# A change to a kernel

A Trainium2 kernel in Tile. Each change is traced through the code before it is run; then its result is given, and at the end why.

## The inputs

From the reference program:

~~~python
kernel_name = 'mk_adj_resnorm_d4_adj_64_5ce835'
~~~

The reference program's inputs, by name, type and shape:

~~~text
x: float32 [3327, 64]
adj: float32 [3327, 3327]
L0_gnn_t: float32 [1]
L1_gnn_att_W: float32 [128, 1]
L1_gnn_att_b: float32 [1]
L2_gnn_W: float32 [2, 128, 64]
L3_gnn_weight: float32 [64, 64]
L3_gnn_bias: float32 [64]
~~~

## The kernel

This version passes the check below. Parts that the changes do not touch are left out, as marked.

~~~python
from contextlib import ExitStack
import numpy as np
import concourse.bass as bass
import concourse.tile as tile
from concourse import mybir
from concourse.masks import make_identity
from concourse._compat import with_exitstack
F32 = mybir.dt.float32
BF16 = mybir.dt.bfloat16
I16 = mybir.dt.int16
I32 = mybir.dt.int32
AF = mybir.ActivationFunctionType
ALU = mybir.AluOpType
AX = mybir.AxisListType
PSUM = bass.MemoryType.PSUM
P = 128
N = 3327
NB = 26
NP = NB * P
D = 64
CW = 416
HALF = NP // 2
NBH = NB // 2
def slot(jb):
    return 2 * (jb % NBH) + jb // NBH
CPH = HALF // CW
QW = NP // 4
CPQ = QW // CW
EARLY = 4
LATE = 2
UNDER_WAY = 4
LN_EPS = 1e-5
MIN_NORM = 1e-15
ATANH_MAX = float(np.float32(1.0 - 1e-7))
MAX_NORM = 1.0 - 0.004
# ... lines 36 to 47 left out
AHEAD = 3
STEP = float(2**7)
# ... lines 50 to 63 left out
):
    nc = tc.nc
    const = ctx.enter_context(tc.tile_pool(name="const", bufs=1))
    small = ctx.enter_context(tc.tile_pool(name="small", bufs=2))
    xpool = ctx.enter_context(tc.tile_pool(name="xpool", bufs=2))
    early = ctx.enter_context(tc.tile_pool(name="early", bufs=1))
# ... lines 70 to 75 left out
    ident = const.tile([P, P], F32, name="ident")
    make_identity(nc, ident)
    lj = const.tile([P, NB, D], F32, name="lj")
# ... lines 79 to 87 left out
    ones = const.tile([P, 1], F32, name="ones")
# ... lines 89 to 99 left out
    warm = const.tile([P, 1], F32, name="warm_r")
    nc.scalar.activation(warm, ones, AF.Sqrt)
    kept = {}
    for jb in range(NB - 1, NB - EARLY - 1, -1):
        kept[jb] = early.tile([P, NP], F32, name=f"kept_{jb}")
# ... lines 105 to 108 left out
    w2_dg = const.tile([P, 4, P], F32, name="w2_dg")
    both_m = const.tile([P, 2 * P], F32, name="both_m")
    w3_dg = both_m[:, P:]
# ... lines 112 to 116 left out
    with nc.allow_non_contiguous_dma(reason="two short columns"):
        for h in range(2):
            rows = slice(h * D, (h + 1) * D)
# ... lines 120 to 131 left out
    tri_f = const.tile([P, P], F32, name="tri_f")
# ... lines 133 to 141 left out
    center = both_m[:, :P]
    nc.vector.memset(center, 0.0)
    for h in range(2):
        rows = slice(h * D, (h + 1) * D)
# ... lines 146 to 150 left out
    all_m = const.tile([P, P + 2], F32, name="all_m")
    nc.vector.tensor_copy(all_m[:, :P], ident)
    nc.vector.tensor_copy(all_m[:, P:], ident[:, D - 1 :: D])
    for h in range(2):
        rows, last = slice(h * D, (h + 1) * D), slice((h + 1) * D - 1, (h + 1) * D)
        nc.vector.tensor_scalar(all_m[rows, last], ident[rows, last], -1.0, None, ALU.add)
    but_last = const.tile([P, 2], F32, name="but_last")
# ... lines 158 to 160 left out
    tri = const.tile([P, P], BF16, name="tri")
    rest = const.tile([P, P], BF16, name="rest")
    def block(pool, jb, **kw):
        at = pool.tile([P, NP], F32, **kw)
        nc.sync.dma_start(at, adjT[jb * P : (jb + 1) * P, :])
        return at
    fours = [(g, min(4, NBH - g)) for g in range(0, NBH, 4)]
    threes = [(g, min(3, NBH - g)) for g in range(0, NBH, 3)]
    def bc(v, width=D):
        return v.unsqueeze(2).to_broadcast([P, NB, width])
    def stat(tag):
        return small.tile([P, NB], F32, tag=tag, name=tag)
    def dot(nat, a, b, tag):
        prod = nat.tile([P, NB, D], F32, tag="prod", name=f"prod_{tag}")
# ... lines 175 to 179 left out
        nc.vector.tensor_reduce(r, prod, axis=AX.X, op=ALU.add)
        return r
    def rsqrt(v, tag, w=NB):
        r0 = stat(f"{tag}_r0")[:, :w]
# ... lines 184 to 192 left out
    def layernorm(nat, h, xn):
        mean = stat("ln_mean")
        nc.vector.tensor_reduce(mean, h, axis=AX.X, op=ALU.add)
        nc.vector.tensor_scalar(mean, mean, 1.0 / D, None, ALU.mult)
        nc.vector.tensor_tensor(h, h, bc(mean), ALU.subtract)
        var = dot(nat, h, h, "ln_var")
        nc.vector.tensor_scalar(var, var, 1.0 / D, LN_EPS, ALU.mult, ALU.add)
        nc.vector.tensor_tensor(xn, h, bc(rsqrt(var, "ln")), ALU.mult)
    def to_columns(ps, src, width, dst, name):
        for g in range(0, NB, 4):
            n = min(4, NB - g)
            pt = ps.tile([P, 4 * P], F32, tag="pt", name=f"pt_{name}_{g}")
            for c in range(n):
                nc.tensor.transpose(pt[:width, c * P : (c + 1) * P], src[:, slot(g + c), :], ident)
            copy = nc.vector.tensor_copy if (g // 4) % 2 else nc.scalar.copy
            copy(dst[:width, g * P : (g + n) * P], pt[:width, : n * P])
    def by_half(v):
        return v.rearrange("p (n h) d -> p n h d", h=2)
    def stack_columns(ps, src, dst, name):
        pairs = by_half(src)
        for g in range(0, NBH, 4):
            n = min(4, NBH - g)
            pt = ps.tile([P, 4 * P], F32, tag="pt", name=f"pt_{name}_{g}")
            for c in range(n):
                nc.tensor.transpose(
                    pt[:, c * P : (c + 1) * P],
                    pairs[:, g + c].rearrange("p h d -> p (h d)"),
                    ident,
                )
            copy = nc.vector.tensor_copy if (g // 4) % 2 else nc.scalar.copy
            copy(dst[:, g * P : (g + n) * P], pt[:, : n * P])
    def to_rows(ps, src, width, name):
        per = 512 // width
        for g, n in ((0, 7), (7, 6), (13, 7), (20, 6)):
            pt = ps.tile([P, per, width], F32, tag="pr", name=f"pr_{name}_{g}")
            for c in range(n):
                nc.tensor.transpose(
                    pt[:, c, :], src[:width, (g + c) * P : (g + c + 1) * P], ident[:width, :width]
                )
            yield g, n, pt[:, :n, :]
    def layer_3_constants():
        nc.gpsimd.tensor_copy(tri, tri_f)
        nc.gpsimd.tensor_scalar(rest, tri_f, -1.0, -STEP, ALU.mult, ALU.add)
        nc.gpsimd.tensor_scalar(w3_dg, w3_dg, float(2**27), None, ALU.mult)
    def centred_weights(ps):
        pw = ps.tile([P, P], F32, name="pw_3")
# ... lines 239 to 245 stand in the diff
        l3m = None
        in_order = ctx.enter_context(ExitStack())
        in_order.enter_context(tc.manual_schedule(engines={mybir.EngineType.PE}))
        steps = [(h, jb) for h in range(2) for jb in range(NB - 1, -1, -1)]
        mask, ws = {}, {}
        def masks(q):
            nonlocal l3m
            if l3m is None:
                more_ctx.close()
                l3m = ctx.enter_context(
                    tc.tile_pool(name="l3m", bufs=AHEAD + 3, reuse_waits="tile")
# ... lines 257 to 260 left out
            half = slice(h * HALF, (h + 1) * HALF)
            if jb in kept:
                at = kept[jb][:, half]
            else:
                at = l3w.tile([P, HALF], F32, tag="ah", bufs=4, name=f"ah_{h}_{jb}")
                nc.sync.dma_start(at, adjT[jb * P : (jb + 1) * P, half])
            mask[q] = l3m.tile([P, HALF], BF16, tag="mask", name=f"mask_{h}_{jb}")
            nc.vector.tensor_scalar(mask[q], at, 0.0, None, ALU.not_equal)
        groups = fours
        def to_stack(ps, src, dst, g, n, copy, name):
            pt = ps.tile([P, 4 * P], F32, tag="pt", name=f"pt_{name}_{g}")
            for c in range(n):
                nc.tensor.transpose(
                    pt[:, c * P : (c + 1) * P],
                    by_half(src)[:, g + c].rearrange("p h d -> p (h d)"), ident,
                )
            copy(dst[:, g * P : (g + n) * P], pt[:, : n * P])
        def node_products(ps, hT, w, g, n, name):
            pt = ps.tile([P, 4, 2, D], F32, tag="pn", name=f"pn_{name}_{g}")
# ... lines 280 to 287 left out
        l3c = ctx.enter_context(
            tc.tile_pool(name="l3c", bufs=1, space=PSUM, side="right", reuse_waits="tile")
# ... lines 290 to 297 left out
        with tc.tile_pool(name="l2p", bufs=2, space=PSUM, reuse_waits="tile") as l2p:
            for k in range(2):
                hw = lj
                nxt = cols.tile([P, HALF], F32, tag="hT", name=f"hT_{k + 1}")
                begun = set()
                def turned(i):
                    to_stack(l2p, x2, hT, *groups[i], nc.scalar.copy, "x2")
                groups = fours if k else threes
                def top(i, copy=nc.vector.tensor_copy):
                    g, n = groups[i]
                    pn = node_products(l2p, hT, w2_dg[:, 2 * k, :], g, n, f"l2_{k}")
                    copy(by_half(hw)[:, g : g + n], pn)
                def bottom(c):
                    nc.tensor.matmul(
                        acc[c], w2_dg[:, 2 * k + 1, :], hT[:, c * CW : (c + 1) * CW],
                        start=c not in begun, stop=False, skip_group_check=True,
                    )
                    begun.add(c)
                def add(c, jb, last=False):
                    for h in range(2):
                        o = h * HALF + c * CW
                        nc.tensor.matmul(
                            acc[c][h * D : (h + 1) * D, :], hw[:, slot(jb), :],
                            blocks[jb][:, o : o + CW], start=c not in begun, stop=last,
# ... lines 322 to 324 left out
                stay = list(kept)
                if k:
                    stay.sort(key=lambda jb: jb >= NB - EARLY)
                n_end = 3 if k else 2
                stay, end = stay[:-n_end], stay[-n_end:]
                others = [jb for jb in range(NB) if jb not in kept and jb not in ready]
                share = -(-len(others) // len(stay))
                order = list(ready)
                if k:
                    order, others, share = order + others[:5], others[5:], 3
# ... lines 335 to 341 stand in the diff
                    turned(2)
                    top(1)
                    for c in range(CPH):
                        add(c, order[0])
                    turned(3)
                    top(2)
                    turned(4)
                    top(3)
                    for c in range(CPH):
                        add(c, order[1])
                    top(4)
                    for c in range(CPH):
                        bottom(c)
# ... lines 355 to 361 stand in the diff
                    top(1)
                    bottom(2)
                    for c in range(CPH - 1):
                        add(c, order[0])
                    top(2)
                    bottom(CPH - 1)
                    add(CPH - 1, order[0])
                    top(3)
                    order = order[1:]
                seen, held = {}, {}
                for i, jb in enumerate(order):
                    if jb not in blocks:
                        if len(seen) % (UNDER_WAY + 2) < 2 and (k == 0 or len(seen) < 2):
                            blocks[jb] = held[jb] = block(more, jb, tag="bt", name=f"bt_l2_{k}_{jb}")
                        else:
                            blocks[jb] = block(strm, jb, tag="at", name=f"at_l2_{k}_{jb}")
# ... lines 378 to 383 stand in the diff
                def chunk_end(c):
                    for jb in end:
                        add(c, jb, jb == end[-1])
                    nc.scalar.activation(nxt[:, c * CW : (c + 1) * CW], acc[c], AF.Tanh)
                if k:
                    break
                for c in range(CPH):
                    chunk_end(c)
                last = sorted(list(seen)[-UNDER_WAY - 2 :], key=lambda jb: jb not in held)
                ready = {jb: seen[jb] for jb in last}
                hT = nxt
        def count(c, mat, q, start):
            for e in range(2):
                of = slice((2 * c + e) * CW, (2 * c + e + 1) * CW)
                nc.tensor.matmul(
                    cnt[c][:, e, :], mat, mask[q][:, of], start=start,
                    stop=(mat is tri), skip_group_check=True,
                )
        def read(c, q, vector):
# ... lines 403 to 405 left out
            w = l3w.tile(
                [P, 2, CW], BF16, tag=f"w{c}", bufs=LEAD + GROUP + 2, name=f"w_{h}_{jb}_{c}"
# ... lines 408 to 413 left out
        def advance(c, q):
            if q + 1 >= len(steps):
                return
            first = steps[q + 1][1] == NB - 1
# ... lines 418 to 426 left out
        kept = {jb: at for jb, at in kept.items() if jb >= NB - EARLY}
        l3n = ctx.enter_context(tc.tile_pool(name="l3n", bufs=1, reuse_waits="tile"))
        hid = l3n.tile([P, NB, D], F32, name="hid")
        sq = l3n.tile([P, NB, D], F32, name="sq")
        var = stat("l_var")
# ... lines 432 to 434 left out
        l3w = ctx.enter_context(tc.tile_pool(name="l3w", bufs=2, reuse_waits="tile"))
# ... lines 436 to 438 left out
        both = {}
        def slots(i):
            g, n = parts[i]
            return slice(2 * g, 2 * (g + n))
# ... lines 443 to 449 left out
            pt = l3t.tile([P, 4, 2 * P], F32, tag="both", name=f"both_{i}")
# ... lines 451 to 458 left out
        def squares(i):
            nc.scalar.activation(halves(sq[:, slots(i)]), both[i][0], AF.Square, scale=0.125)
        def sums(i):
            nc.vector.tensor_reduce(var[:, slots(i)], sq[:, slots(i)], axis=AX.X, op=ALU.add)
        def roots(sl):
            v, y, t, p = (t[:, sl] for t in (var, y_all, e_all, p_all))
            tt, stt = nc.vector.tensor_tensor, nc.vector.scalar_tensor_tensor
# ... lines 466 to 492 left out
        def rest_of(i):
            sl = slots(i)
            nc.vector.tensor_tensor(rr[:, sl], rr[:, sl], s12[:, sl, 0, :], ALU.subtract)
        def other_parts(i):
            sl = slots(i)
            nc.scalar.copy(s12[:, sl, 1, :], rr[:, sl])
            nc.gpsimd.tensor_tensor(s3[:, sl], rr[:, sl], s12[:, sl, 1, :], ALU.subtract)
        with tc.tile_pool(name="l3t", bufs=2, space=PSUM, reuse_waits="tile") as l3t:
# ... lines 501 to 549 left out
        l3a = ctx.enter_context(
            tc.tile_pool(name="l3a", bufs=2, space=PSUM, reuse_waits="tile")
# ... lines 552 to 555 left out
        def products(q, c):
            h, jb = steps[q]
            first, last = jb == NB - 1, jb == 0
# ... lines 559 to 602 left out
        def store(queue, h, hh, s):
            o = h * HALF
            last = min(s.stop, (N - o) // P)
# ... lines 606 to 634 left out
        def last_out(h, accT):
# ... lines 636 to 655 left out
            rows = N - h * HALF - (NBH - 1) * P
            for s, queue in zip(parts, (nc.sync, nc.scalar, nc.sync)):
# ... lines 658 to 660 left out
                if store(queue, h, hh, s):
                    nc.scalar.dma_start(out[N - rows :], hh[:rows, NBH - 1])
# ... lines 663 to 683 left out
                    products(p, c)
                if q < len(steps):
                    advance(c, q)
                if turn:
                    next(first_out)
            if first_out is not None and not turn:
                next(first_out, None)
        last_out(1, sums_out(1))
# ... lines 692 to 699 stand in the diff
        )
        vq = l1.tile([P, 3, NB], F32, name="vq")
        rq = l1.tile([P, 2, NB], F32, name="rq")
        r2 = l1.tile([P, 2, NB], F32, name="r2")
        flag = l1.tile([1, 1], I32, name="flag")
        xc = xpool.tile([P, NB, D], F32, tag="x", name="xc")
        vec, sca = nc.vector.tensor_tensor, nc.vector.tensor_scalar
        stt = nc.vector.scalar_tensor_tensor
        with tc.tile_pool(name="l1a", bufs=1) as l1a, tc.tile_pool(
            name="l1ap", bufs=1, space=PSUM
        ) as l1ap:
# ... lines 711 to 713 left out
            xT = l1a.tile([P, HALF], F32, name="xT_0")
            idle = l1ap.tile([P, 4 * P], F32, name="idle")
            for _ in range(3):
                nc.tensor.matmul(idle, ident, center_4, start=True, stop=True)
            pw = l1ap.tile([P, 4], F32, name="pw")
            attw_c = l1a.tile([P, 4], F32, name="attw_c")
            halves = (slice(0, None, 2), slice(1, None, 2))
            for h in halves:
                nc.vector.tensor_reduce(sums[:, h], x0[:, h, :], axis=AX.X, op=ALU.add)
            for h in halves:
                stt(
                    xc[:, h, :], sums[:, h].unsqueeze(2).to_broadcast([P, NBH, D]), -1.0 / D,
                    x0[:, h, :], op0=ALU.mult, op1=ALU.add,
                )
            for h, c in zip(halves, (x0, xc)):
                nc.gpsimd.tensor_tensor(
                    lj[:, h, : D - 1], c[:, h, : D - 1],
                    c[:, h, D - 1 : D].to_broadcast([P, NBH, D - 1]), ALU.subtract,
                )
            pr = l1ap.tile([P, NBH, 2, 2], F32, name="pr")
            turned = []
            for i, g in enumerate(range(0, NBH, 4)):
                n = min(4, NBH - g)
                pt = l1ap.tile([P, 4 * P], F32, tag="pt", bufs=4, name=f"pt_x_{g}")
# ... lines 738 to 757 left out
            nc.vector.tensor_reduce(lows, low, axis=AX.X, op=ALU.add)
            root = l1a.tile([P, 2, NB], F32, name="root")
            n_low = l1ap.tile([1, 1], F32, name="n_low")
            for i, (g, n) in enumerate(turned):
                if i == 3:
                    nc.tensor.matmul(n_low, lows, ones, start=True, stop=True)
# ... lines 764 to 768 left out
                if i in (0, 3):
                    w = 2 if i else 4
                    nc.tensor.matmul(
                        idle[:, : w * P], ident, center_4[:, :w], start=True, stop=True
                    )
            nc.scalar.activation(root, vq[:, :2], AF.Sqrt)
            nc.scalar.activation(warm, ones, AF.Sigmoid)
            nc.vector.reciprocal(root, root)
            t = l1a.tile([P, 2, NB], F32, name="t")
            vec(t, vq[:, :2], root, ALU.mult)
            nc.vector.tensor_copy(flag, n_low)
            vec(t, t, root, ALU.mult)
            stt(r2, t, -3.0, root, op0=ALU.add, op1=ALU.mult)
            prs = pr.rearrange("p n h t -> p (n h) t")
            stt(lf, prs[:, :, 0], -0.5 * LOG_NORM, r2[:, 0], op0=ALU.mult, op1=ALU.mult)
            stt(rb, prs[:, :, 1], -0.5 * LOG_NORM, r2[:, 0], op0=ALU.mult, op1=ALU.mult)
            nc.vector.reciprocal(rq, vq[:, 1:])
            sca(rb, rb, attb_sb, None, ALU.add)
            sca(s, r2[:, 1], -0.45, None, ALU.mult)
            vec(g1, vq[:, 2], rq[:, 0], ALU.mult)
            vec(ga, vq[:, 1], rq[:, 1], ALU.mult)
            stt(inv_s, vq[:, 1], -0.5 / 0.9, r2[:, 1], op0=ALU.mult, op1=ALU.mult)
            sca(aa, g1, -1.0, 1.0, ALU.mult, ALU.add)
# ... lines 792 to 798 stand in the diff
                name="n1c", bufs=1, space=PSUM, reuse_waits="tile"
            ) as n1c, ExitStack() as pairs:
                first_ps = ExitStack()
# ... lines 802 to 808 stand in the diff
                lfT = n1.tile([NB, P], F32, name="lfT")
                lf_rows = dram.tile([NB, P], F32, name="lf_rows")
                xv = n1.tile([P, NB, D], F32, name="xv")
                lbh = lb.rearrange("p (h k) -> p h k", h=2)
                TW = [P, 2, CW]
                order = [
                    b + NBH * h
                    for g in (range(12, 8, -1), range(8, 4, -1), range(4, 0, -1), (0,))
# ... lines 817 to 819 left out
                def load(cp, jb):
                    of = slice(cp * 2 * CW, (cp + 1) * 2 * CW)
                    if jb in kept:
                        return kept[jb].rearrange("p (h k) -> p h k", h=2)[:, :, of]
                    at = n1w.tile([P, 2, 2 * CW], F32, tag="at", bufs=4, name=f"at1_{cp}_{jb}")
                    rows = adjT[jb * P : (jb + 1) * P, :].rearrange("p (h k) -> p h k", h=2)
                    nc.sync.dma_start(at, rows[:, :, of])
# ... lines 827 to 829 left out
                def attention(pair):
                    if pair >= len(tiles) // 2:
                        return
                    cp, jb, _ = tiles[2 * pair]
                    at, sl = load(cp, jb), slot(jb)
                    sg = n1w.tile([P, 2, 2 * CW], F32, tag="sg", name=f"sg_{pair}")
                    lbs = lbh[:, :, cp * 2 * CW : (cp + 1) * 2 * CW]
                    def sigmoid(of):
                        nc.scalar.activation(
                            sg[:, :, of], lbs[:, :, of], AF.Sigmoid, bias=rb[:, sl : sl + 1]
                        )
                    chunks = (slice(0, CW), slice(CW, 2 * CW))
# ... lines 842 to 850 left out
                def products(t):
# ... lines 852 to 856 left out
                    pq = n1q.tile([P, 2, 512], F32, tag="pq", name=f"pq_{t}")[:, :, :CW]
                    for h in range(2):
                        rows = slice(h * D, (h + 1) * D)
# ... lines 860 to 864 left out
                def linear(t):
                    if t >= len(tiles):
                        return
                    one = slice(slot(tiles[t][1]), slot(tiles[t][1]) + 1)
# ... lines 869 to 900 left out
                def left(pt, b, n):
                    for k in range(n):
                        sl = slot(b + k)
# ... lines 904 to 945 left out
                    pt = n1q.tile([P, 2, 512], F32, tag="pq", name=f"prep_{name}")
                    return [made(pt[:, k], *part) for k, part in enumerate(parts)]
                def made(pt, make, b, n):
                    dst, src = make(pt, b, n)
                    def copy(to=nc.scalar.copy):
                        to(dst, src)
                        if make is right and b < 9:
                            change_over(b, n)
                    return copy
                def rows_of_i(first, last):
                    sl = slice(2 * first, 2 * last)
# ... lines 957 to 961 left out
                def rows_of_sums(jb):
                    sl = slot(jb)
# ... lines 964 to 973 left out
                with tc.manual_schedule(
                    engines={
# ... lines 976 to 978 left out
                ):
                    copy = nc.vector.tensor_copy
# ... lines 981 to 1008 left out
                    n1q = pairs.enter_context(
                        tc.tile_pool(name="n1q", bufs=3, space=PSUM, reuse_waits="tile")
# ... lines 1011 to 1020 left out
                    for t in range(len(tiles)):
# ... lines 1022 to 1034 left out
                        if t == len(tiles) - 4:
                            of = slice(0, 2 * CW)
                            nc.gpsimd.tensor_tensor(xm[:, of], mT[:, of], ljT[0][:, of], ALU.mult)
                        if t == len(tiles) - 3:
                            pq = n1q.tile([P, 2, 512], F32, tag="pq", name="pq_early")
                            pm = pq[:, :, : 3 * (P + 2)].rearrange("p a (k w) -> p a k w", k=3)
                            for b in range(6):
                                nc.tensor.matmul(
                                    pm[:, b // 3, b % 3], mT[:, b * P : (b + 1) * P], all_m,
                                    start=True, stop=True,
                                )
                        if t == len(tiles) - 2:
                            nc.scalar.activation(
                                sq_e.rearrange("p (a k h) d -> p a k (h d)", a=2, k=3),
                                pm[..., :P], AF.Square,
                            )
# ... lines 1051 to 1071 stand in the diff
                    r = st(tag)
                    vec(r, a, b, op)
                    return r
                def lin(a, scale, shift, tag, op0=mul, op1=add):
                    r = st(tag)
                    sca(r, a, scale, shift, op0, op1)
                    return r
                def both(a, scalar, b, tag, op0, op1):
                    r = st(tag)
# ... lines 1081 to 1103 stand in the diff
                            pm[:, k], mT[:, (g + k) * P : (g + k + 1) * P], all_m,
# ... lines 1105 to 1138 stand in the diff
                ux = of(sub, gp, ka, "ux")
# ... lines 1140 to 1154 stand in the diff
                uy = of(mul, th, ux, "uy")
                y2 = of(mul, th, th, "y2")
                be = of(mul, th, g2, "be")
                y1 = lin(y2, 1.0, None, "y1", add, ALU.bypass)
                ca = both(uy, 2.0, y1, "ca", mul, add)
# ... lines 1160 to 1222 stand in the diff
            with tc.tile_pool(name="g0", bufs=1) as g0:
                nc.vector.tensor_copy(aa, dot(g0, x1, x1, "a"))
            sca(g1, aa, -1.0, 1.0, ALU.mult, ALU.add)
            xn2 = stat("xn2")
            sca(xn2, aa, MIN_NORM * MIN_NORM, None, ALU.max)
            nc.vector.tensor_copy(rxn, rsqrt(xn2, "xn"))
            vec(xn, xn2, rxn, ALU.mult)
            sca(gs, g1, MIN_NORM, None, ALU.max)
            sca(gs, gs, -256.0, None, ALU.mult)
            n2 = stat("n2")
            sca(n2, aa, MIN_DIST2, None, ALU.max)
            rn = rsqrt(n2, "pn")
            pn = stat("pn")
            vec(pn, n2, rn, ALU.mult)
            sca(pn, pn, ATANH_MAX, None, ALU.min)
            lm = stat("lm")
            nc.scalar.activation(lpn, pn, AF.Ln, bias=1.0, scale=1.0)
            nc.scalar.activation(lm, pn, AF.Ln, bias=1.0, scale=-1.0)
            vec(lpn, lpn, lm, ALU.subtract)
            vec(lpn, lpn, rn, ALU.mult)
            sca(lpn, lpn, 0.5, None, ALU.mult)
            with tc.tile_pool(name="g1", bufs=1) as gp:
                wl_neg = gp.tile([D, P], F32, name="wl_neg")
                nc.vector.memset(wl_neg, -1.0)
                sca(wl_neg, wl_neg, attw_sb[:, 0:1], None, ALU.mult)
                mT = gp.tile([D + 1, NP], F32, name="mTg")
                xv = gp.tile([P, NB, D + 1], F32, name="xvg")
                nrb = gp.tile([P, NB], F32, name="nrb")
                xrT = gp.tile([D + 2, NP], F32, name="xrT")
                xdT = gp.tile([D + 2, NP], F32, name="xdT")
                xeT = gp.tile([D + 2, NP], F32, name="xeT")
                lneg = gp.tile([P, NP], F32, name="lneg")
                a3 = aa.unsqueeze(2)
                with tc.tile_pool(name="g1a", bufs=1) as ga_, tc.tile_pool(
# ... lines 1257 to 1284 left out
                with tc.tile_pool(name="g1w", bufs=1) as gw, tc.tile_pool(
                    name="g1acc", bufs=1, space=PSUM
                ) as gacc, tc.tile_pool(name="g1p", bufs=2, space=PSUM) as gpp:
                    for q in range(NP // CW):
                        of = slice(q * CW, (q + 1) * CW)
                        acc = gacc.tile([D + 1, CW], F32, tag="acc", name=f"accg_{q}")
                        for jb in range(NB):
                            k = f"{q}_{jb}"
                            at = gw.tile([P, CW], F32, tag="at", bufs=2, name=f"atg_{k}")
# ... lines 1294 to 1313 left out
                            pq = gw.tile([P, CW], F32, tag="pq", name=f"pqg_{k}")
# ... lines 1315 to 1322 left out
                            st = gw.tile([P, CW], F32, tag="st", name=f"st_{k}")
# ... lines 1324 to 1338 left out
                with tc.tile_pool(name="g1t", bufs=2, space=PSUM) as gt:
                    for i, (g, n, pt) in enumerate(to_rows(gt, mT, D + 1, "m")):
                        copy = nc.vector.tensor_copy if i % 2 else nc.scalar.copy
                        copy(m[:, slot(g) : slot(g) + 2 * n - 1 : 2, :], pt)
        def any_end(m, x1, x2):
            with tc.tile_pool(name="l1e", bufs=1) as l1e:
                xm = dot(l1e, x1, m[:, :, :D], "xm")
# ... lines 1346 to 1356 left out
                u2 = dot(l1e, u, u, "u2")
# ... lines 1358 to 1361 left out
                th = stat("th")
# ... lines 1363 to 1366 left out
                y2 = dot(l1e, tmp, tmp, "y2")
                uy = dot(l1e, u, tmp, "uy")
                p1, ca, dn = stat("p1"), stat("ca"), stat("dn")
                nc.vector.tensor_scalar(p1, uy, 2.0, 1.0, ALU.mult, ALU.add)
                nc.vector.tensor_tensor(ca, p1, y2, ALU.add)
                nc.vector.tensor_tensor(dn, u2, y2, ALU.mult)
                nc.vector.tensor_tensor(dn, dn, p1, ALU.add)
                nc.vector.tensor_scalar(dn, dn, MIN_NORM, None, ALU.max)
                nc.vector.reciprocal(dn, dn)
# ... lines 1376 to 1378 left out
                nc.vector.tensor_tensor(u, u, bc(dn), ALU.mult)
                on2 = dot(l1e, u, u, "on2")
                nc.vector.tensor_scalar(on2, on2, MIN_NORM * MIN_NORM, None, ALU.max)
                pf = stat("pf")
                nc.vector.tensor_scalar(pf, rsqrt(on2, "on"), MAX_NORM, 1.0, ALU.mult, ALU.min)
                nc.vector.tensor_tensor(u, u, bc(pf), ALU.mult)
                nc.vector.tensor_tensor(u, u, x1, ALU.add)
                layernorm(l1e, u, x2)
        def blocks_ahead(arm):
            ahead_ctx = arm.enter_context(ExitStack())
            late = ahead_ctx.enter_context(
                tc.tile_pool(name="late", bufs=1, side="right", reuse_waits="tile")
            )
            strm = ahead_ctx.enter_context(
                tc.tile_pool(name="strm", bufs=UNDER_WAY, side="right", reuse_waits="tile")
            )
            all_kept, ready = dict(kept), {}
            for jb in range(UNDER_WAY):
                ready[jb] = block(strm, jb, tag="at", name=f"at_l2_0_{jb}")
            for jb in range(NB - EARLY - LATE, NB - EARLY):
                all_kept[jb] = block(late, jb, name=f"kept_{jb}")
            return all_kept, ready, ahead_ctx, strm
        x2 = xpool.tile([P, NB, D], F32, tag="x", name="x2")
        n_below = nc.values_load(flag[0:1, 0:1])
        with tc.If(n_below == 0) as norms:
# ... lines 1404 to 1416 stand in the diff
                with tc.tile_pool(name="g1m", bufs=1) as g1m:
                    m = g1m.tile([P, NB, D + 1], F32, name="m")
                    any_norm(m, x1)
                    layer_3_constants()
                    with tc.tile_pool(name="g3", bufs=1, space=PSUM) as g3:
# ... lines 1422 to 1428 stand in the diff
    xp = np.zeros((NP, D), np.float32)
    xp[:N] = np.asarray(x)
    adjT = np.zeros((NP, NP), np.float32)
    adjT[:N, :N] = np.asarray(adj).T
    arrays = {
        "in_x": xp,
        "in_adjT": adjT,
        "in_att_w": np.ascontiguousarray(L1_gnn_att_W),
# ... lines 1437 to 1442 left out
    args = [
        nc.dram_tensor(name, a.shape, mybir.dt.from_np(a.dtype), kind="ExternalInput").ap()
        for name, a in arrays.items()
# ... lines 1446 to 1451 left out
~~~

## The check

Each version is built for the chip and then run in the instruction-level simulator with its race detector on. The run must end, and the outputs must be finite and agree with the reference within bounds. A version can fail by a data race, a semaphore race, a deadlock, NaN or inf, wrong values, a read of memory that it has not written, or a refusal by the build. The simulator fills memory that was never written with NaN and refuses most reads of bytes that still belong to an earlier tile. Tile gives a tile its slot at its first write; tiles of one tag take their slots in the order in which the code first writes them, while other ready work may be reordered; a deadlock over slots is found when the kernel is built.

## Change 1, to the kernel above

~~~diff
--- before.py
+++ after.py
@@ -239,7 +239,7 @@
         nc.tensor.matmul(pw, center, w3_dg, start=True, stop=True)
         nc.scalar.copy(w3_dg, pw)
     @with_exitstack
-    def layers(ctx, x2, x3, kept, ready, ahead_ctx, strm):
+    def layers(ctx, x2, x3, begun_here, kept, ready, ahead_ctx, strm):
         cols = ctx.enter_context(tc.tile_pool(name="cols", bufs=2, reuse_waits="tile"))
         more_ctx = ExitStack()
         more = more_ctx.enter_context(tc.tile_pool(name="more", bufs=2, reuse_waits="tile"))
@@ -335,7 +335,7 @@
                 for i, jb in enumerate(stay):
                     order += [jb] + others[i * share : (i + 1) * share]
                 blocks = {**ready, **kept}
-                if k == 0:
+                if k == 0 and not begun_here:
                     turned(0)
                     turned(1)
                     top(0, nc.scalar.copy)
@@ -355,7 +355,7 @@
                     warm_t = small.tile([P, 1], F32, tag="warm", name="warm_t")
                     nc.scalar.activation(warm_t, ones, AF.Tanh)
                     order = order[2:]
-                else:
+                elif k:
                     top(0)
                     bottom(0)
                     bottom(1)
@@ -378,6 +378,19 @@
                         seen[jb] = blocks[jb]
                     for c in range(CPH):
                         add(c, jb)
+                    if k == 0 and begun_here:
+                        if i == 3:
+                            turned(0)
+                            turned(1)
+                        if i == 4:
+                            turned(2)
+                            turned(3)
+                            turned(4)
+                        if i == 5:
+                            for c in range(CPH):
+                                bottom(c)
+                            warm_t = small.tile([P, 1], F32, tag="warm", name="warm_t")
+                            nc.scalar.activation(warm_t, ones, AF.Tanh)
                     if k and jb in held and len(held) == 2:
                         for q in range(AHEAD + 3):
                             masks(q)
@@ -692,8 +705,9 @@
     with tc.tile_pool(name="l1", bufs=1) as l1:
         def l1_stat(name):
             return l1.tile([P, NB], F32, name=name)
-        aa, g1, ga, xn, rxn, gs, gs2, gk, lpn = (
-            l1_stat(name) for name in ("aa", "g1", "ga", "xn", "rxn", "gs", "gs2", "gk", "lpn")
+        aa, g1, ga, xn, rxn, gs, gs2, gk, lpn, aav = (
+            l1_stat(name)
+            for name in ("aa", "g1", "ga", "xn", "rxn", "gs", "gs2", "gk", "lpn", "aav")
         )
         s, inv_s, gas, dl, al, xf, lf, rb = (
             l1_stat(name) for name in ("s", "inv_s", "gas", "dl", "al", "xf", "lf", "rb")
@@ -792,7 +806,7 @@
             vec(gas, ga, s, ALU.mult)
             stt(lj[:, :, D - 1], aa, 1.0, inv_s, op0=ALU.add, op1=ALU.mult)
         in_order.close()
-        def near_sphere(mT, xm, sq_e, t_e):
+        def near_sphere(mT, ljT_0, xm, sq_e, t_e, p_e):
             with tc.tile_pool(name="n1", bufs=1, reuse_waits="tile") as n1, tc.tile_pool(
                 name="n1w", bufs=2, reuse_waits="tile"
             ) as n1w, tc.tile_pool(
@@ -802,7 +816,7 @@
                 n1p = first_ps.enter_context(
                     tc.tile_pool(name="n1p", bufs=1, space=PSUM, reuse_waits="tile")
                 )
-                ljT = [n1.tile([P, HALF], F32, name=f"ljT_{k}") for k in range(2)]
+                ljT = [ljT_0, n1.tile([P, HALF], F32, name="ljT_1")]
                 ri = mT.rearrange("p (n d) -> p n d", d=D)
                 riT = n1.tile([P, HALF], F32, name="riT")
                 lb = n1.tile([P, NP], F32, name="lb")
@@ -1051,21 +1065,27 @@
                             nc.scalar.copy(
                                 t_e.rearrange("p (a k h) -> p a k h", a=2, k=3), pm[..., P:]
                             )
-                    of = slice(2 * CW, 3 * CW)
-                    nc.gpsimd.tensor_tensor(xm[:, of], mT[:, of], ljT[0][:, of], ALU.mult)
-                    layer_3_constants()
+                            pe = n1q.tile([P, 2, 512], F32, tag="pq", name="pe_early")[:, 0, :12]
+                            for b in range(6):
+                                nc.tensor.matmul(
+                                    pe[:, 2 * b : 2 * b + 2], xm[:, b * P : (b + 1) * P], but_last,
+                                    start=True, stop=True,
+                                )
+                            nc.scalar.copy(p_e, pe)
                     nc.vector.tensor_scalar(gs, g1, MIN_NORM, -256.0, ALU.max, ALU.mult)
                     vec(gk, gs, ga, ALU.mult)
                     vec(gs2, gs, gs, ALU.mult)
                     stt(rxn, r2[:, 0], -0.5, inv_s, op0=ALU.mult, op1=ALU.mult)
                     vec(xn, aa, rxn, ALU.mult)
-        def near_end(mT, xm, sq_e, t_e, x2):
+                    sca(aav, aa, 1.0 / D, LN_EPS, ALU.mult, ALU.add)
+        def near_end(mT, ljT, xm, sq_e, t_e, p_e, x2):
             mul, add, sub = ALU.mult, ALU.add, ALU.subtract
             with tc.tile_pool(name="l1e", bufs=1) as l1e, tc.tile_pool(
-                name="l1t", bufs=1, space=PSUM
-            ) as l1t, tc.tile_pool(name="l1m", bufs=5, space=PSUM) as l1m:
-                prod = l1e.tile([P, NB, D], F32, name="prod_xm")
-                sqm = l1e.tile([P, NB, D], F32, name="prod_mm")
+                name="l1w", bufs=4, space=PSUM
+            ) as l1w, tc.tile_pool(name="l1t", bufs=1, space=PSUM) as l1t, tc.tile_pool(
+                name="l1m", bufs=3, space=PSUM
+            ) as l1m:
+                sqm = l1e.tile([P, 14, D], F32, name="sq_m")
                 def st(tag):
                     return l1e.tile([P, NB], F32, name=f"e_{tag}")
                 def of(op, a, b, tag):
@@ -1081,23 +1101,22 @@
                     stt(r, a, scalar, b, op0=op0, op1=op1)
                     return r
                 in_order = tc.manual_schedule(
-                    engines={mybir.EngineType.PE, mybir.EngineType.Activation, mybir.EngineType.DVE}
+                    engines={
+                        mybir.EngineType.PE, mybir.EngineType.Activation, mybir.EngineType.DVE,
+                        mybir.EngineType.Pool,
+                    }
                 )
                 in_order.__enter__()
-                gss = of(mul, gs, s, "gss")
-                gks = both(gk, -2.0, s, "gks", mul, mul)
-                aav = lin(aa, 1.0 / D, LN_EPS, "aav")
-                idle = l1t.tile([P, 512], F32, name="idle_e")
-                def awake(t):
-                    nc.tensor.matmul(
-                        idle[:NB, :], t, xc[:, :8].rearrange("p n d -> p (n d)"),
-                        start=True, stop=True,
-                    )
-                gt = st("gt")
-                p, q = st("p"), st("q")
-                nc.vector.tensor_reduce(q[:, :12], sq_e, axis=AX.X, op=add)
+                def halves_of(v):
+                    return v.rearrange("p (n h) d -> p n h d", h=2)
+                def flat(v):
+                    return v.rearrange("p n d -> p (n d)")
+                def one(v, sl, width=D):
+                    return v[:, sl].unsqueeze(2).to_broadcast([P, sl.stop - sl.start, width])
+                def slots(g, n):
+                    return slice(2 * g, 2 * (g + n))
                 pms = {}
-                def both_products(g, n):
+                def m_and_t(g, n):
                     pm = l1m.tile([P, 3, P + 2], F32, tag="pm", name=f"pm_{g}")[:, :n]
                     for k in range(n):
                         nc.tensor.matmul(
@@ -1105,34 +1124,73 @@
                             start=True, stop=True,
                         )
                     pms[g] = pm
-                for g, n in threes[2:]:
-                    both_products(g, n)
-                pe = l1t.tile([P, 9, 2], F32, name="pe")
-                for k in range(9):
-                    nc.tensor.matmul(
-                        pe[:, k], xm[:, k * P : (k + 1) * P], but_last, start=True, stop=True
-                    )
-                for g, n in threes[:2]:
-                    both_products(g, n)
-                for g, n in threes[2:]:
-                    m = pms[g][:, :, :P].rearrange("p n (h d) -> p n h d", h=2)
-                    nc.scalar.activation(by_half(sqm)[:, g : g + n], m, AF.Square)
-                    if g > 6:
-                        vec(by_half(prod)[:, g : g + n], m, by_half(xc)[:, g : g + n], mul)
-                vec(gt[:, :12], t_e, gk[:, :12], mul)
-                for g, n in threes[2:]:
-                    sl = slice(2 * g, 2 * (g + n))
+                def m_of(g):
+                    return pms[g][:, :, :P].rearrange("p n (h d) -> p n h d", h=2)
+                def m_out(g, n):
+                    nc.scalar.copy(halves_of(x2[:, slots(g, n)]), m_of(g))
+                def squares(g, n):
+                    sl = slice(2 * (g - 6), 2 * (g - 6 + n))
+                    nc.scalar.activation(halves_of(sqm[:, sl]), m_of(g), AF.Square)
+                def x_times_m(c):
+                    sl = slice(c * CW, (c + 1) * CW)
+                    vec(xm[:, sl], mT[:, sl], ljT[:, sl], mul)
+                pe = l1t.tile([P, 7, 2], F32, name="pe")
+                def p_of(first, last):
+                    for k in range(first, last):
+                        nc.tensor.matmul(
+                            pe[:, k - 6], xm[:, k * P : (k + 1) * P], but_last,
+                            start=True, stop=True,
+                        )
+                gt, q, k, ps = st("gt"), st("q"), st("k"), st("ps")
+                gp = st("gp")
+                def t_of(g, n):
+                    sl = slots(g, n)
                     vec(
                         gt[:, sl].rearrange("p (n h) -> p n h", h=2), pms[g][:, :, P:],
                         gk[:, sl].rearrange("p (n h) -> p n h", h=2), mul,
                     )
-                nc.vector.tensor_reduce(p[:, 18:], prod[:, 18:], axis=AX.X, op=add)
-                nc.vector.tensor_reduce(q[:, 12:], sqm[:, 12:], axis=AX.X, op=add)
-                nc.vector.tensor_copy(p[:, :18], pe.rearrange("p n h -> p (n h)"))
-                k = of(mul, p, gks, "k")
+                def in_bank(name):
+                    return l1w.tile([P, 4 * P], F32, tag="w", name=name)
+                x_times_m(2)
+                gss = of(mul, gs, s, "gss")
+                gks = both(gk, -2.0, s, "gks", mul, mul)
+                x_times_m(3)
+                m_and_t(6, 3)
+                m_and_t(9, 3)
+                m_and_t(12, 1)
+                p_of(6, 9)
+                p_of(9, NBH)
+                squares(6, 3)
+                squares(9, 3)
+                squares(12, 1)
+                nc.scalar.activation(w3_dg, w3_dg, AF.Copy, scale=float(2**27))
+                nc.vector.tensor_reduce(q[:, :12], sq_e, axis=AX.X, op=add)
+                vec(gt[:, :12], t_e, gk[:, :12], mul)
+                vec(k[:, :12], p_e, gks[:, :12], mul)
+                vec(gp[:, :12], p_e, gss[:, :12], mul)
+                vec(ps[:, :12], p_e, s[:, :12], mul)
+                for g, n in ((6, 3), (9, 3), (12, 1)):
+                    t_of(g, n)
+                nc.vector.tensor_reduce(q[:, 12:18], sqm[:, :6], axis=AX.X, op=add)
+                nc.vector.tensor_reduce(q[:, 18:], sqm[:, 6:], axis=AX.X, op=add)
+                late = pe.rearrange("p n h -> p (n h)")
+                vec(k[:, 12:], late, gks[:, 12:], mul)
+                vec(gp[:, 12:], late, gss[:, 12:], mul)
                 vec(k, k, gt, add)
-                gp = of(mul, p, gss, "gp")
-                vec(p, p, s, mul)
+                vec(ps[:, 12:], late, s[:, 12:], mul)
+                first = in_bank("first_w")
+                nc.tensor.transpose(first[:, :P], all_m[:, :P], ident)
+                nc.tensor.matmul(
+                    first[:, P : 2 * P], center, w2_dg[:, 0, :], start=True, stop=True
+                )
+                nc.tensor.matmul(first[:, 2 * P : 3 * P], center, w3_dg, start=True, stop=True)
+                all_mT, w_m, w_x = (
+                    l1e.tile([P, P], F32, name=name) for name in ("all_mT", "w_m", "w_x")
+                )
+                rows_63 = st("rows_63")[:, :1]
+                vec(rows_63, but_last[:, :1], but_last[:, 1:], add)
+                nc.scalar.copy(all_mT, first[:, :P])
+                nc.scalar.activation(w_x, first[:, P : 2 * P], AF.Copy, scale=rows_63)
                 ka = of(mul, k, aa, "ka")
                 gq = of(mul, gs2, q, "gq")
                 u2 = both(gp, -2.0, ka, "u2", mul, add)
@@ -1140,15 +1198,25 @@
                 vec(u2, u2, k, mul)
                 vec(ux, ux, rxn, mul)
                 vec(u2, u2, gq, add)
-                awake(u2)
-                centred_weights(l1t)
                 th = lin(u2, -1.0, -MIN_NORM, "th", add, ALU.min)
                 g2 = lin(u2, -1.0, 1.0, "g2")
                 nc.vector.reciprocal(th, th)
                 vec(g2, g2, rxn, mul)
                 vec(th, th, xn, mul)
-                awake(th)
                 arg, th = th, st("tanh")
+                second = in_bank("second_w")
+                nc.tensor.matmul(second[:, :P], all_mT, w2_dg[:, 0, :], start=True, stop=True)
+                xs = [in_bank(f"x_w_{g}") for g, _ in fours[:2]]
+                def times(pt, rows, w, g, n):
+                    for i in range(n):
+                        nc.tensor.matmul(
+                            pt[:, i * P : (i + 1) * P], rows[:, (g + i) * P : (g + i + 1) * P], w,
+                            start=True, stop=True,
+                        )
+                def x_out(pt, g, n):
+                    nc.scalar.copy(flat(lj[:, slots(g, n)]), pt[:, : n * P])
+                times(xs[0], ljT, w_x, *fours[0])
+                times(xs[1], ljT, w_x, *fours[1])
                 nc.scalar.activation(th, arg, AF.Tanh, scale=-1.0)
                 warm_e = st("warm")
                 nc.scalar.activation(warm_e[:, :1], ones, AF.Sqrt)
@@ -1160,63 +1228,73 @@
                 vec(y2, y2, u2, mul)
                 ck = of(mul, ca, k, "ck")
                 al = of(mul, ca, gs, "al")
+                dn = lin(y2, 1.0, None, "dn", add, ALU.bypass)
                 vec(be, be, ck, sub)
-                alp = of(mul, al, p, "alp")
+                alp = of(mul, al, ps, "alp")
+                al2 = of(mul, al, al, "al2")
                 bea = of(mul, be, aa, "bea")
-                al2 = of(mul, al, al, "al2")
+                stt(dn, uy, 2.0, dn, op0=mul, op1=add)
+                vec(al2, al2, q, mul)
                 n2 = both(alp, 2.0, bea, "n2", mul, add)
-                vec(al2, al2, q, mul)
+                sca(dn, dn, MIN_NORM, None, ALU.max)
                 vec(n2, n2, be, mul)
                 vec(alp, alp, bea, add)
+                vec(dn, dn, dn, mul)
                 vec(n2, n2, al2, add)
-                awake(n2)
-                root = lin(n2, MIN_NORM * MIN_NORM, None, "root", ALU.max, ALU.bypass)
-                dn = lin(y2, 1.0, None, "dn", add, ALU.bypass)
-                stt(dn, uy, 2.0, dn, op0=mul, op1=add)
-                sca(dn, dn, MIN_NORM, None, ALU.max)
-                def rsqrt2(v, tag):
-                    r0 = st(f"{tag}_r")
+                root = both(n2, 1.0 / MAX_NORM**2, dn, "root", mul, ALU.max)
+                nc.scalar.copy(w_m, second[:, :P])
+                nc.scalar.copy(w3_dg, first[:, 2 * P : 3 * P])
+                def table_root(v, tag):
+                    r0, r = st(f"{tag}_s"), st(f"{tag}_r")
                     nc.scalar.activation(r0, v, AF.Sqrt)
-                    awake(v)
-                    nc.vector.reciprocal(r0, r0)
-                    t = of(mul, v, r0, f"{tag}_t")
-                    vec(t, t, r0, mul)
-                    stt(t, t, -3.0, r0, op0=add, op1=mul)
-                    return t
-                r0 = st("rdn")
-                nc.vector.reciprocal(r0, dn)
-                on = rsqrt2(root, "on")
-                f = both(on, -0.5 * MAX_NORM, r0, "f", mul, ALU.min)
-                vec(n2, n2, f, mul)
-                vec(al, al, f, mul)
-                stt(n2, alp, 2.0, n2, op0=mul, op1=add)
-                vec(be, be, f, mul)
-                vec(n2, n2, f, mul)
-                sca(be, be, 1.0, None, add)
-                stt(n2, n2, 1.0 / D, aav, op0=mul, op1=add)
+                    nc.vector.reciprocal(r, r0)
+                    return r0, r
+                r0, r = table_root(root, "on")
+                x_out(xs[0], *fours[0])
+                x_out(xs[1], *fours[1])
+                rest_x = in_bank("x_w_8")
+                times(rest_x, ljT, w_x, *fours[2])
+                m_and_t(0, 3)
+                last_x = in_bank("x_w_12")
+                times(last_x, ljT, w_x, *fours[3])
+                m_and_t(3, 3)
+                hv = of(mul, root, aav, "hv")
+                stt(hv, n2, 1.0 / D, hv, op0=mul, op1=add)
+                vec(r, root, r, mul)
+                vec(r, r, r0, add)
+                var = of(mul, r, alp, "var")
+                stt(var, var, 1.0 / D, hv, op0=mul, op1=add)
+                stt(be, r, 0.5, be, op0=mul, op1=add)
+                r0, t = table_root(var, "ln")
+                x_out(last_x, *fours[3])
+                x_out(rest_x, *fours[2])
+                mw = [in_bank(f"m_w_{g}") for g, _ in fours]
+                for (g, n), pt in zip(fours, mw):
+                    times(pt, mT, w_m, g, n)
                 vec(be, be, s, mul)
-                r = rsqrt2(n2, "ln")
-                stt(be, r, -0.5, be, op0=mul, op1=mul)
-                stt(al, r, -0.5, al, op0=mul, op1=mul)
-                awake(al)
-                bx = l1e.tile([P, NB, D], F32, name="bx")
-                rows = [slice(2 * g, 2 * (g + n)) for g, n in threes]
-                def one(v, sl):
-                    return v[:, sl].unsqueeze(2).to_broadcast([P, sl.stop - sl.start, D])
-                for sl in rows[:2]:
-                    nc.gpsimd.tensor_tensor(bx[:, sl], xc[:, sl], one(be, sl), mul)
-                for sl in rows[2:]:
-                    for k in range(sl.start, sl.stop):
-                        nc.scalar.activation(bx[:, k], xc[:, k], AF.Copy, scale=be[:, k : k + 1])
-                def halves_of(v):
-                    return v.rearrange("p (n h) d -> p n h d", h=2)
-                ms = [pm[:, :, :P].rearrange("p n (h d) -> p n h d", h=2) for _, pm in sorted(pms.items())]
-                vec(ms[0], ms[0], halves_of(one(al, rows[0])), mul)
-                for i, sl in enumerate(rows):
-                    if i + 1 < len(rows):
-                        vec(ms[i + 1], ms[i + 1], halves_of(one(al, rows[i + 1])), mul)
-                    vec(halves_of(x2[:, sl]), ms[i], halves_of(bx[:, sl]), add)
+                n_r = of(mul, var, t, "n_r")
+                vec(n_r, n_r, t, mul)
+                stt(n_r, n_r, -3.0, t, op0=add, op1=mul)
+                alpha, beta = dl, xf
+                stt(alpha, n_r, -0.5, al, op0=mul, op1=mul)
+                stt(beta, n_r, -0.5, be, op0=mul, op1=mul)
+                for b, g, n in ((0, 0, 1), (0, 1, 3), (3, 12, 1), (1, 4, 4), (2, 8, 4)):
+                    sl = slots(g, n)
+                    pt = mw[b].rearrange("p (n d) -> p n d", d=D)
+                    pt = pt[:, sl.start - 8 * b : sl.stop - 8 * b]
+                    vec(pt, pt, one(alpha, sl), mul)
+                    vec(lj[:, sl], lj[:, sl], one(beta, sl), mul)
+                    vec(lj[:, sl], lj[:, sl], pt, add)
+                for g, n in ((6, 3), (9, 3), (12, 1), (0, 3), (3, 3)):
+                    m_out(g, n)
+                for g, n in threes:
+                    sl = slots(g, n)
+                    vec(x2[:, sl], x2[:, sl], one(alpha, sl), mul)
+                    vec(xc[:, sl], xc[:, sl], one(beta, sl), mul)
+                    vec(x2[:, sl], x2[:, sl], xc[:, sl], add)
                 in_order.__exit__(None, None, None)
+                nc.gpsimd.tensor_copy(tri, tri_f)
+                nc.gpsimd.tensor_scalar(rest, tri_f, -1.0, -STEP, ALU.mult, ALU.add)
         def any_norm(m, x1):
             keep((NB - 3, NB - 4))
             vec(x1, xc, bc(s), ALU.mult)
@@ -1404,13 +1482,15 @@
             with ExitStack() as arm:
                 with tc.tile_pool(name="n1m", bufs=1) as n1m:
                     mT = n1m.tile([P, HALF], F32, name="mT")
+                    ljT_0 = n1m.tile([P, HALF], F32, name="ljT_0")
                     sq_e = n1m.tile([P, 12, D], F32, name="sq_e")
                     t_e = n1m.tile([P, 12], F32, name="t_e")
-                    xm = x2.rearrange("p n d -> p (n d)")[:, : 3 * CW]
-                    near_sphere(mT, xm, sq_e, t_e)
+                    p_e = n1m.tile([P, 12], F32, name="p_e")
+                    xm = x2.rearrange("p n d -> p (n d)")
+                    near_sphere(mT, ljT_0, xm, sq_e, t_e, p_e)
                     blocks = blocks_ahead(arm)
-                    near_end(mT, xm, sq_e, t_e, x2)
-                layers(x2, xc, *blocks)
+                    near_end(mT, ljT_0, xm, sq_e, t_e, p_e, x2)
+                layers(x2, xc, True, *blocks)
         with norms.Else():
             with ExitStack() as arm:
                 x1 = xc
@@ -1422,7 +1502,7 @@
                         centred_weights(g3)
                     blocks = blocks_ahead(arm)
                     any_end(m, x1, x2)
-                layers(x2, xc, *blocks)
+                layers(x2, xc, False, *blocks)
 def kernel(x, adj, L0_gnn_t, L1_gnn_att_W, L1_gnn_att_b, L2_gnn_W, L3_gnn_weight, L3_gnn_bias):
     import concourse.bacc as bacc
     from concourse.bass_utils import run_bass_kernel_spmd
~~~

### Trace

1. Inventory, hunk by hunk.
   - `layers` gains `begun_here`. With it set and k = 0, the opening block is skipped, and `turned`, `bottom` and the Tanh warm-up move to i = 3, 4, 5.
   - `aav` becomes an `l1` stat tile of 26 fp32.
   - `near_sphere` receives `ljT_0` and `p_e`; `ljT[0]` is now the caller's tile.
   - The tail of `near_sphere` drops the third `xm` chunk and `layer_3_constants()`, and adds `pe_early` (tag "pq") and the copy to `p_e`.
   - `near_end` opens PSUM pools `l1w` (4), `l1t` (1) and `l1m` (3 instead of 5), and adds Pool to the manual schedule.
   - The body of `near_end` is rewritten: `m_and_t`, `squares`, `p_of`, banks "w", folded weights `w_m` and `w_x`, and layer 2's first product left in `lj`.
   - The caller allocates `ljT_0` and `p_e`, makes `xm` the full 1664 columns, and passes True or False to `layers`.

2. `layers` at k = 0 with `begun_here`. Does a matmul read `hT` before it is written? `bottom(c)` runs at i = 5; `turned(0..1)` at i = 3 and `turned(2..4)` at i = 4 precede it. `fours` has groups at 0, 4, 8, 12, so indices 0 to 3 exist only: range(0, 13, 4) gives four entries. `turned(4)` would index a fifth. At k = 0, though, the function reads the variable `groups`, which `groups = fours if k else threes` sets to threes before the calls, and threes has five entries (0, 3, 6, 9, 12). The index is legal.

3. Accumulator start. The first `add(c, order[0])` finds c not in `begun` and starts the bank; the later `bottom` uses start=False and adds. The closing lines of `add` are left out, so the point where `begun` is updated inside it cannot be read. The new order only has `add` going first, as the old k = 0 block also did with `add(c, order[0])` before `bottom(c)`.

4. `xm` extent. `x2` is [P, 26, 64], so 1664 columns. The early Pool product writes columns 0 to 832; `pe_early` reads b = 0..5, columns 0 to 768. `x_times_m(2)` writes 832 to 1248 and `x_times_m(3)` writes 1248 to 1664; `p_of` reads k = 6..12, columns 768 to 1664. Each column has a writer ahead of its reader, and `ljT_0` outlives `near_sphere` because it now lives in `n1m`.

5. PSUM space in `near_end`. A "w" tile is 512 × 4 = 2048 B, one bank, four of them. `pe` takes one bank. A "pm" tile is 3 × 130 × 4 = 1560 B, padded to one bank, three of them. 4 + 1 + 3 = 8 banks, which is exactly what the Trainium skill gives on its PSUM page. It fits, with no spare.

6. Tag "w" by hand, four slots. `first_w`, `second_w`, `x_w_0` and `x_w_4` fill them. `x_w_8` needs one slot freed, and `second_w` goes first: its last reader is `nc.scalar.copy(w_m, second[:, :P])`, issued on ScalarE ahead of `table_root(root, "on")`. `x_w_12` then needs `first_w` gone: last reader `nc.scalar.copy(w3_dg, first[:, 2 * P : 3 * P])`, just after that. Both copies depend only on earlier TensorE work. The four `m_w` tiles then wait for the `x_out` copies of the four x banks, all issued on ScalarE earlier in the code than any `m_out`. This tag has no cycle of its own.

7. Tag "pm" by hand, three slots. First writes run `pm_6`, `pm_9`, `pm_12`, `pm_0`, `pm_3`. The first three take all three slots. Then `m_and_t(0, 3)` must write `pm_0`, a fourth tile. Which slot is free? The readers of `pm_6` are `squares(6, 3)`, `t_of(6, 3)` and `m_out(6, 3)`. Its release depends on all of them, so `pm_0` waits for `m_out(6, 3)`. `pm_9` and `pm_12` offer no way out: their `m_out` calls come later still, in the same loop `for g, n in ((6, 3), (9, 3), (12, 1), (0, 3), (3, 3)):`.

8. Can ScalarE reach `m_out(6, 3)` while TensorE stands at `m_and_t(0, 3)`? Orders as written:
   - TensorE: `times(rest_x, ...)`, `m_and_t(0, 3)`, `times(last_x, ...)`, `m_and_t(3, 3)`, then the `m_w` products.
   - ScalarE: `table_root(root, "on")`, `x_out(xs[0])`, `x_out(xs[1])`, `table_root(var, "ln")`, `x_out(last_x, *fours[3])`, `x_out(rest_x, ...)`, then `m_out(6, 3)`.

   `x_out(last_x)` reads the bank that `times(last_x, ...)` fills, and that matmul stands behind `m_and_t(0, 3)` on TensorE. So `m_and_t(0, 3)` waits for `m_out(6, 3)`, which waits behind `x_out(last_x)`, which waits for `times(last_x)`, which waits behind `m_and_t(0, 3)`. The loop closes.

9. Could reordering undo it? `in_order` is entered with PE, Activation, DVE and Pool in its engine set and left only after the `x2` loop. All four links lie inside, so TensorE and ScalarE are held to code order. The removed code had `bufs=5` for its five "pm" tiles and never recycled a slot; the smaller pool has to, with its last readers placed too late.

10. Remaining places. `w3_dg` is scaled by 2^27 on ScalarE before `nc.tensor.matmul(first[:, 2 * P : 3 * P], center, w3_dg, ...)`, which replaces `layer_3_constants` and `centred_weights`; `tri` and `rest` are still written by Pool at the end. Pool's new instructions touch SBUF only. `m_out` writes `x2` over the `xm` bytes, a hazard behind `p_of` in ordinary dependency tracking. In SBUF, `ljT_0` (6656 B) stays through `near_end`, but `prod` and `bx` (6656 B each) leave and `sqm` shrinks to 14 × 64 × 4 = 3584 B, so pressure falls.

11. Weighing. Values, reads and space show no fault in the printed lines. The "pm" slot cycle between TensorE and ScalarE does not depend on timing, since both engines keep written order, and a cycle over slots is found when the kernel is built. The forecast is a deadlock, met before any simulation.

Verdict before the run: it deadlocks (chance of passing: 4 in 100).

### Result

The version deadlocked.

~~~text
DeadlockException: Deadlock detected!
Tile pm_0_2070 (needed by I-2071, InstMatmult from kernel.py::1122) is waiting for a slot of tag 'pm' of pool 'l1m' (bufs=3); all of that tag's slots are held by pm_12_1950, pm_6_1942, pm_9_1946.
Tile at_l2_0_6_2270 (needed by I-2271, InstDMACopy from kernel.py::165) is waiting for a slot of tag 'at' of pool 'strm' (bufs=4); all of that tag's slots are held by at_l2_0_0_1903, at_l2_0_1_1905, at_l2_0_2_1907, at_l2_0_3_1909.
If the tiles on a line above must be live at the same time, raise bufs= for their tag or give some of them another tag.
  line 1528, in kernel: with tile.TileContext(nc) as tc:
~~~

## Trying a fix

Steps 7 and 8 found it: `pm_0_2070`, at the `m_and_t` matmul, waits for a slot of tag 'pm' with `bufs=3`, held by `pm_6_1942`, `pm_9_1946` and `pm_12_1950`. The `at_l2_0_6_2270` line belongs to `layers`, downstream. Releases must precede the refill; PSUM is full.

~~~diff
--- before.py
+++ after.py
@@ -1253,4 +1253,6 @@
                 x_out(xs[0], *fours[0])
                 x_out(xs[1], *fours[1])
+                for g, n in ((6, 3), (9, 3), (12, 1)):
+                    m_out(g, n)
                 rest_x = in_bank("x_w_8")
                 times(rest_x, ljT, w_x, *fours[2])
@@ -1286,5 +1288,5 @@
                     vec(lj[:, sl], lj[:, sl], one(beta, sl), mul)
                     vec(lj[:, sl], lj[:, sl], pt, add)
-                for g, n in ((6, 3), (9, 3), (12, 1), (0, 3), (3, 3)):
+                for g, n in ((0, 3), (3, 3)):
                     m_out(g, n)
                 for g, n in threes:
~~~

The three copies now stand before `m_and_t(0, 3)` in the code and before `x_out(last_x, *fours[3])` on ScalarE, and need only finished products. They overwrite `xm` from column 768, whose readers in `p_of` come earlier. Two of the freed slots serve `pm_0` and `pm_3`; the bank count stays 8. A value fault or race hidden by the build deadlock remains possible, though the printed arithmetic shows none. Chance of passing: 82 in 100.

The patched version passed the check.

The pass confirms the slot cycle was what stopped the build, and it showed no value fault or race behind it; the patched version was not run on a chip. The patch cures the fault. It gives up the late place of three copies on ScalarE, which now stand ahead of the `Sqrt` of `table_root(var, "ln")`. Two freed slots serve `pm_0` and `pm_3`, so moving `m_out(12, 1)` too was not shown to be needed.

## Why change 1 failed

A tile that reuses a slot waits for the last use of the tile that held it, and a manually scheduled engine keeps the written order, so that last use may not stand behind work that waits for the new tile's first write, whether directly or for something queued behind that write on its engine. The rule comes from Tile's slot allocation and `tc.manual_schedule`. Before the change `bufs=5` gave every `pm` tile its own slot, so the late readers did no harm.

On a chip. The build stops while the instructions are being ordered, so no program exists and nothing reaches a chip.

The trace in hindsight. Steps 7 and 8 decided it, and step 9 rightly named the manual order and the old five buffers.

The counts hold: 1560 B per `pm` tile, 4 + 1 + 3 = 8 banks, and five entries in `threes`. Step 3 rested on the left-out end of `add`; the patched version passed with those lines unaltered, as it did with the bank total of step 5 and the `xm` hand-over of step 4. The trace did not foresee the message's second line about `strm`.

To carry over. When a change gives a tag fewer slots than it has tiles inside a manual schedule, find the last use of the tile whose slot is reused, and check that neither that use nor anything ahead of it on its engine waits for the instruction that needs the slot or for work queued behind that instruction.
